# A change to a kernel

A Trainium2 kernel in Tile for eight cores. Each change is traced through the code before it is run; then its result is given, and at the end why.

## The inputs

From the reference program:

~~~python
kernel_name = 'mk_adj_ffn_d2_adj_r2_8b69b6'
~~~

The reference program's inputs, by name, type and shape, before any split over the cores:

~~~text
x: bfloat16 [32, 256, 128]
adj: bfloat16 [256, 256]
L0_gnn_bias_in: bfloat16 [256, 128]
L0_gnn_bias_out: bfloat16 [256, 128]
L0_gnn_gate_w_in: bfloat16 [128, 1]
L0_gnn_gate_b_in: bfloat16 [256, 1]
L0_gnn_gate_w_out: bfloat16 [128, 1]
L0_gnn_gate_b_out: bfloat16 [256, 1]
L0_gnn_loop_gate: bfloat16 [128, 1]
L0_ffn_U_i: bfloat16 [128, 128]
L0_ffn_V_i: bfloat16 [128, 128]
L0_ffn_b_i: bfloat16 [128]
L0_ffn_U_f: bfloat16 [128, 128]
L0_ffn_V_f: bfloat16 [128, 128]
L0_ffn_b_f: bfloat16 [128]
L0_ffn_U_c: bfloat16 [128, 128]
L0_ffn_V_c: bfloat16 [128, 128]
L0_ffn_b_c: bfloat16 [128]
L0_ffn_U_o: bfloat16 [128, 128]
L0_ffn_V_o: bfloat16 [128, 128]
L0_ffn_b_o: bfloat16 [128]
L1_gnn_W1: bfloat16 [256, 128]
L1_gnn_b1: bfloat16 [256]
L1_gnn_g1: bfloat16 [256]
L1_gnn_be1: bfloat16 [256]
L1_gnn_W2: bfloat16 [128, 256]
L1_gnn_b2: bfloat16 [128]
L1_gnn_g2: bfloat16 [128]
L1_gnn_be2: bfloat16 [128]
L1_ffn_Wg: bfloat16 [128, 8]
L1_ffn_bg: bfloat16 [8]
L1_ffn_W1: bfloat16 [8, 128, 512]
L1_ffn_b1: bfloat16 [8, 512]
L1_ffn_W2: bfloat16 [8, 512, 128]
L1_ffn_b2: bfloat16 [8, 128]
~~~

## The kernel

This version passes the check below.

~~~python
from contextlib import ExitStack
import concourse.bass as bass
import concourse.tile as tile
from concourse import mybir
from concourse.libnrt import PhysicalAddress, get_dma_mask_from_physical, logical_to_physical_core_id
from concourse.masks import make_identity
F32 = mybir.dt.float32
BF = mybir.dt.bfloat16
U32 = mybir.dt.uint32
ACT = mybir.ActivationFunctionType
ALU = mybir.AluOpType
AX = mybir.AxisListType
BYHAND = {mybir.EngineType.PE, mybir.EngineType.Activation, mybir.EngineType.DVE, mybir.EngineType.Pool}
L = 8
WARM = 20
G = 2
LNEXP = "natural_log_exp_and_others"
ARS = "abs_reciprocal_sqrt_and_small"
def input_shard_spec():
    return {"x": (("core_a", "core_b", "hbm"), None, None)}
def kernel(tc, ins, outs):
    nc = tc.nc
    out = outs[0]
    x = ins["x"]
    K = 256 // L
    N = K
    B = 4
    S2 = L // 2
    groups = [list(range(8))]
    with (
        tc.sbuf_pool(name="cst", bufs=1) as cp,
        tc.sbuf_pool(name="wrk", bufs=3) as wp,
        tc.sbuf_pool(name="bigp", bufs=1) as bp,
    ):
        ident = cp.tile([128, 128], BF, name="ident")
        make_identity(nc, ident[:])
        x_tm = cp.tile([128, 4, 2, 128], BF, name="x_tm")
        adj = cp.tile([128, 2, 256], BF, name="adj")
        w3k = cp.tile([128, 3], BF, name="w3k")
        gbb = cp.tile([128, 2, 2], BF, name="gbb")
        bias = cp.tile([128, 2, 2, 128], BF, name="bias")
        for c, eng in ((0, nc.sync), (1, nc.scalar)):
            eng.dma_start(out=x_tm[:, 2 * c:2 * c + 2].rearrange("p b h d -> p b (h d)"),
                          in_=x[2 * c:2 * c + 2, :, :].rearrange("b (p h) d -> p b (h d)", h=2))
        for i, nm in enumerate(("L0_gnn_gate_w_in", "L0_gnn_gate_w_out", "L0_gnn_loop_gate")):
            nc.sync.dma_start(out=w3k[:, i:i + 1], in_=ins[nm][:, :])
        nc.sync.dma_start(out=adj[:].rearrange("p h m -> p (h m)"), in_=ins["adj"][:, :].rearrange("(p h) m -> p (h m)", h=2))
        for i, nm in enumerate(("L0_gnn_gate_b_in", "L0_gnn_gate_b_out")):
            nc.sync.dma_start(out=gbb[:, i], in_=ins[nm][:, :].rearrange("(p h) o -> p (h o)", h=2))
        for i, nm in enumerate(("L0_gnn_bias_in", "L0_gnn_bias_out")):
            nc.sync.dma_start(out=bias[:, i].rearrange("p h d -> p (h d)"), in_=ins[nm][:, :].rearrange("(p h) d -> p (h d)", h=2))
        Uw = cp.tile([128, 3, 128], BF, name="Uw")
        Vw = cp.tile([128, 3, 128], BF, name="Vw")
        br = cp.tile([128, 128], BF, name="br")
        nc.gpsimd.memset(br[:], 0.0)
        for gi, gn in enumerate("cio"):
            nc.sync.dma_start(out=Uw[:, gi], in_=ins["L0_ffn_U_" + gn][:, :])
        for gi, gn in enumerate("cio"):
            nc.sync.dma_start(out=br[gi:gi + 1], in_=ins["L0_ffn_b_" + gn][:].rearrange("(o p) -> o p", o=1))
        for gi, gn in enumerate("cio"):
            nc.sync.dma_start(out=Vw[:, gi], in_=ins["L0_ffn_V_" + gn][:, :])
        rowB = cp.tile([48, 128], BF, name="rowB")
        for r0, n, ap in (
            (0, 2, ins["L1_gnn_g1"][:].rearrange("(r c) -> r c", c=128)),
            (2, 2, ins["L1_gnn_be1"][:].rearrange("(r c) -> r c", c=128)),
            (4, 1, ins["L1_gnn_g2"][:].rearrange("(r c) -> r c", c=128)),
            (5, 1, ins["L1_gnn_be2"][:].rearrange("(r c) -> r c", c=128)),
            (6, 32, ins["L1_ffn_b1"][:, :].rearrange("e (t c) -> (e t) c", c=128)),
        ):
            nc.sync.dma_start(out=rowB[r0:r0 + n, :], in_=ap)
        w1n = cp.tile([128, 2, 128], BF, name="w1n")
        nc.sync.dma_start(out=w1n[:], in_=ins["L1_gnn_W1"][:, :].rearrange("(h p) d -> p h d", p=128))
        w2n = cp.tile([128, 256], BF, name="w2n")
        nc.sync.dma_start(out=w2n[:], in_=ins["L1_gnn_W2"][:, :])
        wg = cp.tile([128, 8], BF, name="wg")
        nc.sync.dma_start(out=wg[:], in_=ins["L1_ffn_Wg"][:, :])
        bg = cp.tile([128, 8], BF, name="bg")
        nc.sync.dma_start(out=bg[:], in_=ins["L1_ffn_bg"][:].rearrange("(o e) -> o e", o=1).to_broadcast([128, 8]))
        eb2 = cp.tile([128, 128], BF, name="eb2")
        wdb = cp.tile([128, 8, 128], BF, name="wdb")
        ew1 = cp.tile([128, 8, 512], BF, name="ew1")
        ew2 = cp.tile([128, 8, 4, 128], BF, name="ew2")
        for e in range(0, 8, 4):
            nc.sync.dma_start(out=ew1[:, e:e + 4], in_=ins["L1_ffn_W1"][e:e + 4].rearrange("e d h -> d e h"))
            nc.sync.dma_start(out=ew2[:, e:e + 4], in_=ins["L1_ffn_W2"][e:e + 4].rearrange("e (t p) d -> p (e t) d", p=128))
        cmat = cp.tile([128, 128], BF, name="cmat")
        ocol = cp.tile([128, 1], BF, name="ocol")
        nc.vector.memset(ocol[:], 1.0 / 128)
        ones1 = cp.tile([128, 1], BF, name="ones1")
        nc.vector.memset(ones1[:], 1.0)
        omat = cp.tile([128, 128], BF, name="omat")
        nc.vector.memset(omat[:], 1.0 / 128)
        thr1 = cp.tile([128, 1], BF, name="thr1")
        nc.vector.memset(thr1[:], -(2.0 ** -14))
        epsc = cp.tile([128, 2], F32, name="epsc")
        nc.vector.memset(epsc[:, 0:1], 1e-5)
        nc.vector.memset(epsc[:, 1:2], 1.0)
        nc.scalar.preload_act_table_set(LNEXP)
        mhalf = cp.tile([128, 2], F32, name="mhalf")
        nc.gpsimd.memset(mhalf[:], -0.5)
        def rsq(dst, src):
            nc.scalar.activation(dst, src, ACT.Ln, bias=epsc[:, 0:1])
            nc.scalar.activation(dst, dst, ACT.Exp, scale=-0.5)
        def ars(dst, src):
            return nc.scalar.activation(dst, src, ACT.Abs_reciprocal_sqrt, bias=epsc[:, 0:1])
        x1T = bp.tile([128, 4, 2, 128], BF, name="x1T")
        x2T = bp.tile([128, 4, 2, 128], BF, name="x2T")
        hs = bp.tile([128, B, L, N], BF, name="hs")
        xls = bp.tile([128, B, L, N], BF, name="xls")
        sel = cp.tile([128, 3, N], BF, name="sel")
        nc.gpsimd.tensor_copy(sel[:], ident[:, 0:3].unsqueeze(2).to_broadcast([128, 3, N]))
        colsB = cp.tile([128, 48], F32, name="colsB")
        AhT = cp.tile([128, 2, 256], BF, name="AhT")
        w1T = cp.tile([128, 256], BF, name="w1T")
        w2T = cp.tile([128, 2, 128], BF, name="w2T")
        def spin(ps, n):
            for _ in range(n):
                nc.tensor.matmul(ps, lhsT=ident[:], rhs=x_tm[:, 0:2].rearrange("p b h d -> p (b h d)"), start=True, stop=True)
        with tc.psum_pool(name="psA", bufs=4) as pa, tc.psum_pool(name="psL", bufs=1) as pl, tc.sbuf_pool(name="lst", bufs=2) as lp:
            def pbank(shape, dt=F32):
                return pa.tile(shape, dt, name="pb", tag="pb")
            def xj(t, j):
                return t[:, j // 2, j % 2]
            gsls = [slice(2 * g, 2 * g + 2) for g in range(G)]
            adjT = cp.tile([128, 2, 256], BF, name="adjT")
            adjs = adj[:].rearrange("p h (q r) -> p h r q", r=2)
            xT = bp.tile([128, 8, 128], BF, name="xT")
            w3c = cp.tile([128, 3], BF, name="w3c")
            gb = cp.tile([128, 2, 3], F32, name="gb")
            nc.gpsimd.memset(gb[:], 0.0)
            nc.gpsimd.tensor_copy(gb[:, :, 0], gbb[:, 0])
            nc.gpsimd.tensor_copy(gb[:, :, 1], gbb[:, 1])
            st = wp.tile([128, 8, 6], F32, name="st")
            mv = wp.tile([128, 8, 2], F32, name="mv")
            rstd = wp.tile([128, 8], F32, name="rstd")
            nbias = wp.tile([128, 2, 4], F32, name="nbias")
            xn = bp.tile([128, 4, 2, 128], BF, name="xn")
            zg = [wp.tile([128, 2, 2, 3], F32, name=f"zg{g}") for g in range(G)]
            sg = [wp.tile([128, 2, 2, 3], F32, name=f"sg{g}") for g in range(G)]
            gs = [wp.tile([128, 2, 2], F32, name=f"gs{g}") for g in range(G)]
            x1 = bp.tile([128, 4, 2, 128], BF, name="x1")
            xl = bp.tile([128, 4, 2, 128], BF, name="xl")
            pxt = pbank([128, 8, 128], BF)
            pgp = pbank([128, 3, 32])
            pgs = [pgp[:, 1 + g, 0:16].rearrange("p (q c) -> p q c", c=4) for g in range(G)]
            pw = pgp[:, 0, 0:3]
            def stats(dst, agg, src, g):
                for q in range(4):
                    nc.vector.bn_stats(dst[:, q], xj(src, 4 * g + q))
                for q in range(4):
                    nc.vector.bn_aggr(agg[:, q], dst[:, q])
            def norm_tiles(dst, src, mvx, r, g, qs):
                for q in qs:
                    nc.vector.tensor_scalar(xj(dst, 4 * g + q), xj(src, 4 * g + q), mvx[:, q, 0:1], r[:, q:q + 1], ALU.subtract, ALU.mult)
            def norm_act(dst, src, mvx, r, g, qs):
                for q in qs:
                    nc.scalar.activation(xj(dst, 4 * g + q), xj(src, 4 * g + q), ACT.Identity, bias=nbias[:, g, q:q + 1], scale=r[:, q:q + 1])
            def nb(mvx, r, g):
                nc.vector.scalar_tensor_tensor(nbias[:, g], mvx[:, :, 0], -1.0, r, ALU.mult, ALU.mult)
            def zgate(g):
                nc.vector.tensor_tensor(zg[g][:].rearrange("p b h c -> p (b h) c"), pgs[g][:, :, 0:3],
                                        rstd[:, 4 * g:4 * g + 4].unsqueeze(2).to_broadcast([128, 4, 3]), ALU.mult)
                nc.vector.tensor_tensor(zg[g][:].rearrange("p b h c -> p b (h c)"), zg[g][:].rearrange("p b h c -> p b (h c)"),
                                        gb[:].rearrange("p h c -> p (h c)").unsqueeze(1).to_broadcast([128, 2, 6]), ALU.add)
            def agg_mm(g):
                p = pbank([128, 2, 2, 128])
                for nh in range(2):
                    for mh in range(2):
                        nc.tensor.matmul(p[:, nh], lhsT=adjT[:, mh, nh * 128:(nh + 1) * 128], rhs=xn[:, gsls[g], mh],
                                         start=(mh == 0), stop=(mh == 1))
                return p
            def sv(g, c):
                return sg[g][:, :, :, c].unsqueeze(3).to_broadcast([128, 2, 2, 128])
            def v_in(g, v):
                for b2 in range(2):
                    nc.gpsimd.tensor_tensor(v[:, b2], bias[:, 0], sg[g][:, b2, :, 0].unsqueeze(2).to_broadcast([128, 2, 128]), ALU.mult)
            def v_out(g, v):
                for b2 in range(2):
                    for h in range(2):
                        nc.scalar.activation(v[:, b2, h], bias[:, 1, h], ACT.Copy, scale=sg[g][:, b2, h, 1:2])
            def ln2(g):
                st2 = wp.tile([128, 4, 6], F32, name="st2")
                mv2 = wp.tile([128, 4, 2], F32, name="mv2")
                rstd2 = wp.tile([128, 4], F32, name="rstd2")
                stats(st2[:], mv2[:], x1, g)
                rsq(rstd2[:], mv2[:, :, 1])
                return mv2, rstd2
            def xl_T(g):
                pt = pbank([128, 2, 2, 128], BF)
                for q in range(4):
                    nc.tensor.transpose(pt[:, q // 2, q % 2], xj(xl, 4 * g + q), ident[:])
                return pt
            def xl_evac(g, pt, engs):
                for b2 in range(2):
                    dst = xls[:, 2 * g + b2].rearrange("p (s h) k -> p h k s", h=2)
                    src = pt[:, b2].rearrange("p h (k s) -> p h k s", s=S2)
                    if engs[b2] == "v":
                        nc.vector.tensor_copy(dst, src)
                    else:
                        nc.scalar.copy(dst, src)
            hw = cp.tile([128, 2, B, N], BF, name="hw")
            hst = cp.tile([128, B, N], BF, name="hst")
            cst = cp.tile([128, B, N], F32, name="cst")
            d0 = cp.tile([128, B, N, 2], F32, name="d0")
            io = cp.tile([128, B, 2, N, 2], F32, name="io")
            so = cp.tile([128, B, N, 2], F32, name="so")
            tnc = cp.tile([128, B, N], F32, name="tnc")
            for t in (hw, hst, cst, d0, io, so):
                nc.gpsimd.memset(t[:], 0.0)
            v = [[wp.tile([128, 2, 2, 128], BF, name=f"v{g}_{i}") for i in range(4)] for g in range(G)]
            order = ExitStack()
            order.enter_context(tc.manual_schedule(engines=BYHAND))
            nc.vector.tensor_scalar(cmat[:], ident[:], -1.0 / 128, None, ALU.add)
            for j in range(8):
                nc.tensor.transpose(pxt[:, j, :], xj(x_tm, j), ident[:])
            nc.tensor.matmul(pw, lhsT=cmat[:], rhs=w3k[:], start=True, stop=True)
            for g in range(G):
                stats(st[:, 4 * g:4 * g + 4], mv[:, 4 * g:4 * g + 4], x_tm, g)
                nc.scalar.copy(xT[:, 4 * g:4 * g + 4], pxt[:, 4 * g:4 * g + 4])
                if g == 0:
                    rsq(rstd[:, 0:4], mv[:, 0:4, 1])
            nc.scalar.copy(w3c[:], pw)
            rsq(rstd[:, 4:8], mv[:, 4:8, 1])
            for g in range(G):
                for q in range(4):
                    nc.tensor.matmul(pgs[g][:, q, 0:3], lhsT=xT[:, 4 * g + q, :], rhs=w3c[:], start=True, stop=True)
            pta = pbank([128, 2, 256], BF)
            for mh in range(2):
                for nh in range(2):
                    nc.tensor.transpose(pta[:, mh, nh * 128:(nh + 1) * 128], adjs[:, nh, mh], ident[:])
            norm_tiles(xn, x_tm, mv[:, 0:4], rstd[:, 0:4], 0, range(3))
            nb(mv[:, 4:8], rstd[:, 4:8], 1)
            zgate(0)
            zgate(1)
            nc.scalar.activation(sg[0][:], zg[0][:], ACT.Exp, scale=-1.0)
            norm_tiles(xn, x_tm, mv[:, 0:4], rstd[:, 0:4], 0, (3,))
            nc.scalar.activation(sg[1][:], zg[1][:], ACT.Exp, scale=-1.0)
            nc.scalar.copy(adjT[:], pta[:])
            norm_act(xn, x_tm, mv[:, 4:8], rstd[:, 4:8], 1, (0,))
            def sgr(g):
                nc.vector.tensor_scalar(sg[g][:], sg[g][:], 1.0, None, ALU.add)
                nc.vector.reciprocal(sg[g][:], sg[g][:])
                nc.vector.tensor_tensor(gs[g][:], sg[g][:, :, :, 0], sg[g][:, :, :, 1], ALU.add)
            sgr(0)
            v_in(0, v[0][0])
            v_out(0, v[0][1])
            ps = [pbank([128, 2, 2, 128])]
            spin(ps[0][:].rearrange("p b h d -> p (b h d)"), 3)
            pav = [agg_mm(0)]
            spin(ps[0][:].rearrange("p b h d -> p (b h d)"), 1)
            for k, i in enumerate((0, 1)):
                nc.tensor.matmul(ps[0][:], lhsT=ident[:], rhs=v[0][i][:], start=(k == 0), stop=True, skip_group_check=True)
            nc.vector.tensor_tensor(v[0][2][:], xn[:, gsls[0]], sv(0, 2), ALU.mult)
            sgr(1)
            norm_tiles(xn, x_tm, mv[:, 4:8], rstd[:, 4:8], 1, (1, 2, 3))
            pav.append(agg_mm(1))
            v_in(1, v[1][0])
            nc.gpsimd.tensor_tensor(v[1][2][:], xn[:, gsls[1]], sv(1, 2), ALU.mult)
            v_out(1, v[1][1])
            for b2 in range(2):
                for h in range(2):
                    nc.vector.scalar_tensor_tensor(v[0][3][:, b2, h], pav[0][:, h, b2], gs[0][:, b2, h:h + 1], v[0][2][:, b2, h], ALU.mult, ALU.add)
            for b2 in range(2):
                for h in range(2):
                    nc.scalar.activation(v[1][3][:, b2, h], pav[1][:, h, b2], ACT.Copy, scale=gs[1][:, b2, h:h + 1])
            ps.append(pbank([128, 2, 2, 128]))
            for b2 in range(2):
                nc.tensor.matmul(ps[0][:, b2], lhsT=ident[:], rhs=v[0][3][:, b2], start=False, stop=True, skip_group_check=True)
            for k, i in enumerate((1, 0, 3, 2)):
                nc.tensor.matmul(ps[1][:], lhsT=ident[:], rhs=v[1][i][:], start=(k == 0), stop=(k == 3))
            def x1_of(g):
                nc.vector.scalar_tensor_tensor(x1[:, gsls[g]], ps[g][:], 0.0, x_tm[:, gsls[g]], ALU.max, ALU.add)
            x1_of(0)
            l0 = ln2(0)
            x1_of(1)
            nb(l0[0], l0[1][:], 0)
            norm_act(xl, x1, *l0, 0, (0, 1))
            l1 = ln2(1)
            nc.scalar.preload_act_table_set("sigmoid_and_others")
            norm_tiles(xl, x1, *l0, 0, (2, 3))
            pt0 = xl_T(0)
            norm_tiles(xl, x1, *l1, 1, range(4))
            xl_evac(0, pt0, "aa")
            xl_evac(1, xl_T(1), "vv")
            def gx(p, b, s, a):
                nc.tensor.matmul(p[:, :, a], lhsT=br[:], rhs=sel[:, :, a], start=True, stop=True)
                for gi in range(3):
                    nc.tensor.matmul(p[:, gi, a], lhsT=Uw[:, gi], rhs=xls[:, b, s, 0:N - a.start], start=False, stop=True, skip_group_check=True)
            def gh(p, hin, a):
                for gi in range(3):
                    nc.tensor.matmul(p[:, gi, a], lhsT=Vw[:, gi], rhs=hin[:, a], start=False, stop=True, skip_group_check=True)
            def gact(p, b, a):
                nc.scalar.activation(d0[:, b, a, 1], p[:, 0, a], ACT.Tanh)
                nc.scalar.activation(io[:, b, :, a, 0], p[:, 1:3, a], ACT.Sigmoid)
            def scan(b, a):
                nc.vector.tensor_tensor_scan(so[:, b, a].rearrange("p n t -> p (n t)"), d0[:, b, a].rearrange("p n t -> p (n t)"),
                                             io[:, b, 0, a].rearrange("p n t -> p (n t)"), 0.0, ALU.mult, ALU.add)
                nc.scalar.activation(tnc[:, b, a], so[:, b, a, 1], ACT.Tanh)
            def hout(b, h, a, wout):
                nc.vector.tensor_tensor(h[:, a], io[:, b, 1, a, 0], tnc[:, b, a], ALU.mult)
                if wout:
                    nc.gpsimd.tensor_tensor(io[:, b, 0, :, 1], h, so[:, b, :, 1], ALU.mult)
            def x2_add(eng, b, s0, s1):
                eng.tensor_tensor(
                    x2T[:, b].rearrange("p h (k s) -> p h k s", s=S2)[:, :, :, s0:s1],
                    hs[:, b].rearrange("p (s h) k -> p h k s", h=2)[:, :, :, s0:s1],
                    x1T[:, b].rearrange("p h (k s) -> p h k s", s=S2)[:, :, :, s0:s1], ALU.add)
            steps = [(-(i // L), i % L) if i < 0 else (0, i) for i in range(-WARM, L)]
            deg = wp.tile([128, 2], F32, name="deg")
            dg = wp.tile([128, 2, 128], F32, name="dg")
            dgs = wp.tile([128, 2], F32, name="dgs")
            dinv = cp.tile([128, 2], F32, name="dinv")
            An = wp.tile([128, 2, 256], BF, name="An")
            anT = wp.tile([128, 2, 256], F32, name="anT")
            w1c = wp.tile([128, 2, 128], BF, name="w1c")
            wm = wp.tile([128, 2], F32, name="wm")
            gpm = cp.tile([128, 2, 3], F32, name="gpm")
            def prep_pool():
                av = anT[:].rearrange("p h (q r) -> p h r q", r=2)
                nc.gpsimd.memset(eb2[:], 0.0)
                nc.sync.dma_start(out=eb2[0:8], in_=ins["L1_ffn_b2"][:, :])
                yield
                nc.gpsimd.memset(wdb[:, :, 8:128], 0.0)
                yield
                nc.gpsimd.tensor_copy(anT[:], adj[:])
                yield
                for h in range(2):
                    nc.gpsimd.tensor_tensor(av[:, h, h], av[:, h, h], ident[:], ALU.add)
                    yield
                    nc.gpsimd.tensor_tensor(dg[:, h], adjs[:, h, h], ident[:], ALU.mult)
                    yield
            def prep():
                for g in range(G):
                    pt = pbank([128, 4, 128], BF)
                    for q in range(4):
                        nc.tensor.transpose(pt[:, q], xj(x1, 4 * g + q), ident[:])
                    for b in range(2):
                        nc.vector.tensor_copy(x1T[:, 2 * g + b], pt[:, 2 * b:2 * b + 2])
                        yield
                for h in range(2):
                    nc.vector.tensor_reduce(deg[:, h:h + 1], adj[:, h], AX.X, ALU.add)
                    yield
                nc.vector.tensor_reduce(dgs[:], dg[:], AX.X, ALU.add)
                pcs = pbank([128, 2])
                for mh in range(2):
                    for nh in range(2):
                        nc.tensor.matmul(pcs[:, mh:mh + 1], lhsT=adjs[:, nh, mh], rhs=ones1[:], start=(nh == 0), stop=(nh == 1))
                yield
                nc.vector.tensor_tensor(deg[:], deg[:], pcs[:], ALU.add)
                nc.vector.scalar_tensor_tensor(deg[:], deg[:], 1.0, dgs[:], ALU.add, ALU.subtract)
                nc.gpsimd.tensor_tensor(dinv[:], deg[:], mhalf[:], ALU.pow)
                yield
                pc2 = pbank([128, 48], BF)
                nc.tensor.transpose(pc2[:, 0:38], rowB[0:38, :], ident[0:38, 0:38])
                nc.vector.tensor_copy(colsB[:, 0:38], pc2[:, 0:38])
                nc.vector.tensor_copy(gpm[:, 0, 0:2], pc2[:, 0:2])
                nc.vector.tensor_copy(gpm[:, 0, 2:3], pc2[:, 4:5])
                yield
                nc.vector.tensor_reduce(wm[:], w1n[:], AX.X, ALU.add)
                yield
                nc.vector.tensor_scalar(wm[:], wm[:], 1.0 / 128, None, ALU.mult)
                for h in range(2):
                    nc.vector.tensor_scalar(w1c[:, h], w1n[:, h], wm[:, h:h + 1], None, ALU.subtract)
                yield
                pt = pbank([128, 4, 128], BF)
                for h in range(2):
                    nc.tensor.transpose(pt[:, h], w1c[:, h], ident[:])
                    nc.tensor.transpose(pt[:, 2 + h], w2n[:, h * 128:(h + 1) * 128], ident[:])
                nc.vector.tensor_scalar(An[:, 0], anT[:, 0], dinv[:, 0:1], None, ALU.mult)
                yield
                nc.vector.tensor_copy(w1T[:].rearrange("p (h c) -> p h c", h=2), pt[:, 0:2])
                nc.vector.tensor_copy(w2T[:], pt[:, 2:4])
                yield
                nc.vector.tensor_scalar(An[:, 1], anT[:, 1], dinv[:, 1:2], None, ALU.mult)
                yield
                Ans = An[:].rearrange("p h (q r) -> p h r q", r=2)
                pt = pbank([128, 2, 256], BF)
                for mh in range(2):
                    for nh in range(2):
                        nc.tensor.transpose(pt[:, mh, nh * 128:(nh + 1) * 128], Ans[:, nh, mh], ident[:])
                yield
                for mh in range(2):
                    nc.vector.tensor_scalar(AhT[:, mh], pt[:, mh], dinv[:, mh:mh + 1], None, ALU.mult)
                nc.vector.tensor_scalar(gpm[:, 1], gpm[:, 0], -1.0, None, ALU.mult)
            chunks, pool_chunks = prep(), prep_pool()
            pss = [pl.tile([128, 3, N], F32, name=f"ps{b}") for b in range(B)]
            slots = [(idx, b, s, slice(q, N)) for idx, (q, s) in enumerate(steps) for b in range(B)]
            T = len(slots)
            def hbuf(idx, b):
                if idx >= WARM:
                    return hs[:, b, steps[idx][1]]
                return hst[:, b] if idx == WARM - 1 else hw[:, idx % 2, b]
            def s_gx(k):
                if k < T:
                    idx, b, s, a = slots[k]
                    gx(pss[b], b, s, a)
            def s_gact(k):
                if k < T:
                    idx, b, s, a = slots[k]
                    gact(pss[b], b, a)
            def s_hout(k):
                idx, b, s, a = slots[k]
                hout(b, hbuf(idx, b), a, k + B < T)
                if idx == WARM - 1:
                    nc.gpsimd.tensor_copy(cst[:, b], so[:, b, :, 1])
                if k + B < T:
                    gh(pss[b], hbuf(idx, b), slots[k + B][3])
            adds = [(b, i, i + 1) for i in range(3) for b in range(B)]
            for k in range(2):
                s_gx(k)
                s_gact(k)
            for k in (2, 3, 4):
                s_gx(k)
            for k in range(T):
                idx, b, s, a = slots[k]
                scan(b, a)
                if k:
                    s_hout(k - 1)
                s_gact(k + 2)
                s_gx(k + B + 1)
                if b == B - 1:
                    next(pool_chunks, None)
                    if idx < WARM:
                        next(chunks, None)
                if idx >= WARM + 2 and b % 2 == 0 and adds and adds[0][2] * 2 <= idx - WARM:
                    x2_add(nc.vector, *adds.pop(0))
            s_hout(T - 1)
            for ad in adds:
                x2_add(nc.vector, *ad)
            for _ in chunks:
                pass
            nc.scalar.preload_act_table_set(ARS)
            order.close()
        def exchange(mine, every):
            with tc.collective(replica_groups=groups, shared_outs=[every], sems=1) as cc:
                (recv,) = cc.sems
                cc.remote_dma_broadcast_einops(every, mine, remote_sem=recv, repeat="R p f -> S p R f")
                cc.wait_inc(recv, 16, acquire=[every])
        acc = bp.tile([128, 8, 128], F32, name="acc")
        x2f = x2T[:].rearrange("p b h q -> p (b h q)")
        t3 = [bp.tile([128, 512], BF, name=f"t3_{c}") for c in range(2)]
        with (
            tc.psum_pool(name="psC", bufs=1) as pd,
            tc.psum_pool(name="psC2", bufs=4) as pc_,
        ):
            h1 = [[pd.tile([128, 2, 256], F32, name=f"h1_{i}{c}") for c in range(2)] for i in range(2)]
            tup = wp.tile([128, 2, 3], F32, name="tup")
            nc.gpsimd.memset(tup[:], 1.0)
            sq = bp.tile([128, 4, 2, 128], BF, name="sq")
            mu2 = wp.tile([128, 2, 8], F32, name="mu2")
            rs2 = wp.tile([128, 8], F32, name="rs2")
            ysb = [bp.tile([128, 2, 256], BF, name=f"ysb{b}") for b in range(4)]
            stb = wp.tile([128, 2, 2, 6], F32, name="stb")
            okf = wp.tile([1, 1], U32, name="okf")
            chk = bp.tile([128, 2, 2, B, N], F32, name="chk")
            chs = bp.tile([128, 2, 2, B, N], BF, name="chs")
            nc.gpsimd.memset(chk[:], 0.0)
            def local_c(s0, check=False):
                for g in range(2):
                    if s0 == S2 - 1:
                        nc.vector.tensor_tensor(
                            x2T[:, 2 * g:2 * g + 2].rearrange("p b h (k s) -> p b h k s", s=S2)[:, :, :, :, s0],
                            hs[:, 2 * g:2 * g + 2].rearrange("p b (s h) k -> p b h k s", h=2)[:, :, :, :, s0],
                            x1T[:, 2 * g:2 * g + 2].rearrange("p b h (k s) -> p b h k s", s=S2)[:, :, :, :, s0], ALU.add)
                    else:
                        for b in (2 * g, 2 * g + 1):
                            x2_add(nc.vector, b, s0, S2)
                for g in range(2):
                    nc.vector.tensor_tensor(sq[:, 2 * g:2 * g + 2], x2T[:, 2 * g:2 * g + 2], x2T[:, 2 * g:2 * g + 2], ALU.mult)
                pv = pc_.tile([128, 2, 8], F32, name="pv", tag="pb")
                pys = []
                def py_mm(b):
                    py = pc_.tile([128, 2, 256], F32, name="py", tag="pb")
                    for h in range(2):
                        nc.tensor.matmul(py[:, h], lhsT=x2T[:, b, h], rhs=w1T[:], start=True, stop=True)
                    pys.append(py)
                def pv_mm(src, i):
                    for j in range(8):
                        nc.tensor.matmul(pv[:, i, j:j + 1], lhsT=src[:, j // 2, j % 2], rhs=ocol[:], start=True, stop=True)
                pv_mm(x2T, 0)
                py_mm(0)
                pv_mm(sq, 1)
                py_mm(1)
                py_mm(2)
                nc.vector.tensor_copy(mu2[:, 0], pv[:, 0])
                nc.vector.tensor_tensor(mu2[:, 1], mu2[:, 0], mu2[:, 0], ALU.mult)
                nc.vector.tensor_tensor(rs2[:], pv[:, 1], mu2[:, 1], ALU.subtract)
                ars(rs2[:], rs2[:])
                py_mm(3)
                for b in (0, 2):
                    for h in range(2):
                        nc.vector.tensor_scalar(ysb[b][:, h], pys[b][:, h], rs2[:, 2 * b + h:2 * b + h + 1], None, ALU.mult)
                        nc.scalar.activation(ysb[b + 1][:, h], pys[b + 1][:, h], ACT.Copy, scale=rs2[:, 2 * b + h + 2:2 * b + h + 3])
                for c in range(2):
                    for i in range(2):
                        for b in (2 * c, 2 * c + 1):
                            for h in range(2):
                                nc.tensor.matmul(h1[i][c][:, b % 2], lhsT=ysb[b][:, h, i * 128:(i + 1) * 128], rhs=AhT[:, h],
                                                 start=(h == 0), stop=(h == 1))
                        if c == 0 and i == 0 and check:
                            pk = check_sum1()
                        nc.vector.bn_stats(stb[:, i, c], h1[i][c][:])
                        if c == 0 and i == 0 and check:
                            check_sum2(pk)
                for i in range(2):
                    nc.vector.bn_aggr(tup[:, i, 1:3], stb[:, i].rearrange("p a c -> p (a c)"))
            def check_sq():
                hend, cend = hs[:, :, L - 1, 0:N - 1], so[:, :, 0:N - 1, 1]
                nc.gpsimd.tensor_tensor(chk[:, 0, 0, :, 1:N], hend, hst[:, :, 1:N], ALU.subtract)
                nc.gpsimd.tensor_tensor(chk[:, 0, 1, :, 1:N], cend, cst[:, :, 1:N], ALU.subtract)
                nc.gpsimd.tensor_copy(chk[:, 1, 0, :, 1:N], hend)
                nc.gpsimd.tensor_copy(chk[:, 1, 1, :, 1:N], cend)
                nc.gpsimd.tensor_tensor(chs[:], chk[:], chk[:], ALU.mult)
            def check_sum1():
                pk = pc_.tile([1, 2 * B * N], F32, name="pk", tag="pb")
                nc.tensor.matmul(pk[:], lhsT=ones1[:], rhs=chs[:, 0].rearrange("p a g n -> p (a g n)"), start=True, stop=False)
                nc.tensor.matmul(pk[:], lhsT=thr1[:], rhs=chs[:, 1].rearrange("p a g n -> p (a g n)"), start=False, stop=True)
                return pk
            def check_sum2(pk):
                tot = wp.tile([1, 1], F32, name="tot")
                nc.vector.tensor_reduce(tot[:], pk[:], AX.X, ALU.add)
                nc.vector.tensor_scalar(okf[:], tot[:], 0.0, None, ALU.is_le)
            def ok():
                return nc.values_load(okf[0:1, 0:1], min_val=0, max_val=1)
            def repass():
                nc.gpsimd.tensor_copy(hst[:, :, 1:N], hs[:, :, L - 1, 0:N - 1])
                nc.gpsimd.tensor_copy(cst[:, :, 1:N], so[:, :, 0:N - 1, 1])
                nc.gpsimd.tensor_tensor(io[:, :, 0, :, 1], hst[:], cst[:], ALU.mult)
                hc = [hst[:, b] for b in range(B)]
                a = slice(0, N)
                for s in range(L):
                    for b in range(B):
                        p = pc_.tile([128, 3, N], F32, name="ps", tag="pb")
                        gx(p, b, s, a)
                        gh(p, hc[b], a)
                        gact(p, b, a)
                        scan(b, a)
                    hc = [hs[:, b, s] for b in range(B)]
                    for b in range(B):
                        hout(b, hc[b], a, s < L - 1)
            check_sq()
            with tc.manual_schedule(engines=BYHAND):
                local_c(S2 - 1, True)
            with tc.If(ok() == 0, preferred_fallthrough_block=False):
                repass()
                check_sq()
                check_sum2(check_sum1())
                with tc.If(ok() == 0, preferred_fallthrough_block=False):
                    with tc.For_i(0, K - 1):
                        repass()
                local_c(0)
            order = ExitStack()
            order.enter_context(tc.manual_schedule(engines={mybir.EngineType.PE}))
            warm = wp.tile([128, 1], F32, name="warm")
            ars(warm[:], tup[:, 0, 2:3])
            ev1 = wp.tile([128, 8, 6], F32, name="ev1")
            exchange(tup[:].rearrange("p a c -> p (a c)"), ev1[:])
            mvb = wp.tile([128, 2, 2], F32, name="mvb")
            for i in range(2):
                nc.vector.bn_aggr(mvb[:, i], ev1[:, :, 3 * i:3 * i + 3])
            r1 = wp.tile([128, 2], F32, name="r1")
            sc1 = wp.tile([128, 2, 2], F32, name="sc1")
            sh1 = wp.tile([128, 2], F32, name="sh1")
            ars(r1[:], mvb[:, :, 1])
            nc.vector.tensor_tensor(sc1[:], r1[:].unsqueeze(1).to_broadcast([128, 2, 2]), gpm[:, :, 0:2], ALU.mult)
            nc.vector.scalar_tensor_tensor(sh1[:, 0:1], mvb[:, 0, 0:1], sc1[:, 1, 0:1], colsB[:, 2:3], ALU.mult, ALU.add)
            nc.vector.scalar_tensor_tensor(sh1[:, 1:2], mvb[:, 1, 0:1], sc1[:, 0, 1:2], colsB[:, 3:4], ALU.mult, ALU.subtract)
            hr = [[bp.tile([128, 2, 256], BF, name=f"hr{i}{c}") for c in range(2)] for i in range(2)]
            for c in range(2):
                nc.scalar.activation(hr[0][c][:], h1[0][c][:], ACT.Relu, bias=sh1[:, 0:1], scale=sc1[:, 0, 0:1])
                nc.vector.tensor_scalar(hr[1][c][:], h1[1][c][:], sc1[:, 0, 1:2], sh1[:, 1:2], ALU.mult, ALU.max)
            po = []
            stc = wp.tile([128, 2, 6], F32, name="stc")
            for c in range(2):
                p = pc_.tile([128, 2, 2, 128], F32, name="po", tag="pb")
                for i in range(2):
                    nc.tensor.matmul(p[:], lhsT=w2T[:, i], rhs=hr[i][c][:], start=(i == 0), stop=(i == 1))
                nc.vector.bn_stats(stc[:, c], p[:].rearrange("p b h q -> p (b h q)"))
                po.append(p)
            for c in range(2):
                pa2 = pc_.tile([128, 4, 128], F32, name="pa2", tag="pb")
                for j4 in range(4):
                    nc.tensor.matmul(pa2[:, j4], lhsT=x2f[:, (4 * c + j4) * 128:(4 * c + j4 + 1) * 128], rhs=ident[:],
                                     start=(j4 == 0), stop=True, skip_group_check=True)
                nc.scalar.copy(acc[:, 4 * c:4 * c + 4], pa2[:])
            tu2 = wp.tile([128, 3], F32, name="tu2")
            nc.gpsimd.memset(tu2[:], 1.0)
            nc.vector.bn_aggr(tu2[:, 1:3], stc[:].rearrange("p a c -> p (a c)"))
            ev2 = wp.tile([128, 8, 3], F32, name="ev2")
            exchange(tu2[:], ev2[:])
            mvc = wp.tile([128, 2], F32, name="mvc")
            nc.vector.bn_aggr(mvc[:], ev2[:].rearrange("p a c -> p (a c)"))
            r2 = wp.tile([128, 1], F32, name="r2")
            sc2 = wp.tile([128, 2], F32, name="sc2")
            sh2 = wp.tile([128, 1], F32, name="sh2")
            ars(r2[:], mvc[:, 1:2])
            nc.vector.tensor_tensor(sc2[:], r2[:].to_broadcast([128, 2]), gpm[:, :, 2], ALU.mult)
            nc.vector.scalar_tensor_tensor(sh2[:], mvc[:, 0:1], sc2[:, 1:2], colsB[:, 5:6], ALU.mult, ALU.add)
            nc.vector.tensor_scalar(t3[0][:], po[0][:].rearrange("p b h q -> p (b h q)"), sc2[:, 0:1], sh2[:], ALU.mult, ALU.add)
            nc.scalar.activation(t3[1][:], po[1][:].rearrange("p b h q -> p (b h q)"), ACT.Identity, bias=sh2[:], scale=sc2[:, 0:1])
        every = [bp.tile([128, 8, 256], BF, name=f"every{b}") for b in range(4)]
        obs = [every[b][:, 0].rearrange("p (j d) -> p j d", j=2) for b in range(4)]
        wd = bp.tile([128, 8, 8], F32, name="wd")
        xn4f = bp.tile([128, 1024], BF, name="xn4")
        with (
            tc.psum_pool(name="psM2", bufs=4) as pm2,
            tc.psum_pool(name="psM", bufs=2) as pm,
            tc.sbuf_pool(name="moe", bufs=3) as mp,
        ):
            wdT = wp.tile([128, 8, 128], BF, name="wdT")
            sq2 = bp.tile([128, 1024], BF, name="sq2")
            rs3 = bp.tile([128, 1024], F32, name="rs3")
            iot = cp.tile([128, 8], F32, name="iot")
            nc.gpsimd.iota(iot[:], [[1, 8]], base=0, channel_multiplier=0, allow_small_or_imprecise_dtypes=True)
            def norm():
                pxs = [pm2.tile([128, 512], F32, name="pxe", tag="pm2") for _ in range(2)]
                pvs = [pm2.tile([128, 512], F32, name="pve", tag="pm2") for _ in range(2)]
                for c in range(2):
                    nc.tensor.matmul(pxs[c][:], lhsT=cmat[:], rhs=x2f[:, 512 * c:512 * c + 512], start=True, stop=False)
                spin(pvs[0][:], 4)
                for c in range(2):
                    nc.tensor.matmul(pxs[c][:], lhsT=cmat[:], rhs=t3[c][:], start=False, stop=True)
                nc.scalar.activation(sq2[:, 0:512], pxs[0][:], ACT.Square)
                nc.scalar.activation(sq2[:, 512:1024], pxs[1][:], ACT.Square)
                spin(pvs[0][:], 2)
                for c in range(2):
                    sl = slice(512 * c, 512 * c + 512)
                    nc.tensor.matmul(pvs[c][:], lhsT=omat[:], rhs=sq2[:, sl], start=True, stop=True)
                    la = ars(rs3[:, sl], pvs[c][:])
                    nc.vector.tensor_tensor(xn4f[:, sl], pxs[c][:], rs3[:, sl], ALU.mult)
                with tc.issue_after(la.ins):
                    nc.scalar.preload_act_table_set("gelu_and_others")
            def gating():
                plg = pm2.tile([128, 8, 8], F32, name="plg", tag="pm2")
                for j in range(8):
                    nc.tensor.matmul(plg[:, j], lhsT=xn4f[:, j * 128:(j + 1) * 128], rhs=wg[:], start=True, stop=True)
                lg = wp.tile([128, 8, 8], F32, name="lg")
                nc.vector.tensor_tensor(lg[:], plg[:], bg[:].unsqueeze(1).to_broadcast([128, 8, 8]), ALU.add)
                m8 = wp.tile([128, 8, 8], F32, name="m8")
                i8 = wp.tile([128, 8, 8], U32, name="i8")
                for j in range(8):
                    nc.vector.max(m8[:, j], lg[:, j])
                for j in range(8):
                    nc.vector.max_index(i8[:, j], m8[:, j], lg[:, j])
                if8 = wp.tile([128, 8, 2], F32, name="if8")
                nc.vector.tensor_copy(if8[:], i8[:, :, 0:2])
                w12 = wp.tile([128, 8, 2], F32, name="w12")
                nc.vector.tensor_tensor(w12[:, :, 0], m8[:, :, 0], m8[:, :, 1], ALU.subtract)
                nc.scalar.activation(w12[:, :, 0], w12[:, :, 0], ACT.Tanh, scale=0.5)
                nc.vector.tensor_scalar(w12[:, :, 1], w12[:, :, 0], -0.5, 0.5, ALU.mult, ALU.add)
                nc.vector.tensor_scalar(w12[:, :, 0], w12[:, :, 0], 0.5, 0.5, ALU.mult, ALU.add)
                eq = wp.tile([128, 8, 8], F32, name="eq")
                iob = iot[:].unsqueeze(1).to_broadcast([128, 8, 8])
                for t in range(2):
                    dst = wd if t == 0 else eq
                    nc.vector.tensor_tensor(dst[:], iob, if8[:, :, t].unsqueeze(2).to_broadcast([128, 8, 8]), ALU.is_equal)
                    nc.vector.tensor_tensor(dst[:], dst[:], w12[:, :, t].unsqueeze(2).to_broadcast([128, 8, 8]), ALU.mult)
                nc.vector.tensor_tensor(wd[:], wd[:], eq[:], ALU.add)
                nc.vector.tensor_copy(wdb[:, :, 0:8], wd[:])
            def wd_T():
                pwt = pm2.tile([128, 8, 128], BF, name="pwt", tag="pm2")
                for j in range(8):
                    nc.tensor.transpose(pwt[:, j], wdb[:, j], ident[:])
                nc.vector.tensor_copy(wdT[:], pwt[:])
            def to_acc(c, lhs, rhs):
                pac = pm2.tile([128, 4, 128], F32, name="pac", tag="pm2")
                for j4 in range(4):
                    nc.tensor.matmul(pac[:, j4], lhsT=lhs(j4), rhs=rhs, start=(j4 == 0), stop=True, skip_group_check=True)
                nc.vector.tensor_tensor(acc[:, c * 4:c * 4 + 4], acc[:, c * 4:c * 4 + 4], pac[:], ALU.add)
            def mm1(e, t, o, n, hsb):
                p = pm.tile([128, 1024], F32, name="pm1", tag="pm1")
                if e == 0 and t == 0:
                    spin(p[:, 0:512], 4)
                for c in range(0, n, 512):
                    w = min(512, n - c)
                    nc.tensor.matmul(p[:, c:c + w], lhsT=ew1[:, e, t * 128:(t + 1) * 128], rhs=xn4f[:, o + c:o + c + w], start=True, stop=True)
                nc.scalar.activation(hsb[:, t, 0:n], p[:, 0:n], ACT.Gelu, bias=colsB[:, 6 + e * 4 + t:7 + e * 4 + t])
            def mm2(e, t, o, n, hsb, p2):
                nj = n // 128
                if t == 0:
                    p2 += [pm2.tile([128, min(4, nj - k), 128], F32, name="pm2", tag="pm2") for k in range(0, nj, 4)]
                for j in range(nj):
                    nc.tensor.matmul(p2[j // 4][:, j % 4], lhsT=hsb[:, t, j * 128:(j + 1) * 128], rhs=ew2[:, e, t],
                                     start=(t == 0 and j % 4 == 0), stop=True, skip_group_check=True)
                for j in range(nj) if t == 3 else ():
                    jj = o // 128 + j
                    dst = obs[jj // 2][:, jj % 2] if e == 7 else acc[:, jj]
                    nc.vector.scalar_tensor_tensor(dst, p2[j // 4][:, j % 4], wd[:, jj, e:e + 1], acc[:, jj], ALU.mult, ALU.add)
            norm()
            work = [(e, 0, 1024) for e in range(5)] + [(e, 0, 768) for e in (5, 6, 7)] + [(e, 768, 256) for e in (5, 6, 7)]
            todo = []
            for e, o, n in work:
                hsb = mp.tile([128, 4, n], BF, name=f"hsb{n}")
                p2 = []
                for t in range(4):
                    mm1(e, t, o, n, hsb)
                    if e == 0 and t == 0:
                        gating()
                    if e == 0 and t in (1, 2):
                        to_acc(t - 1, lambda j: t3[t - 1][:, j * 128:(j + 1) * 128], ident[:])
                    if e == 1 and t == 2:
                        wd_T()
                    if e == 2 and t < 2:
                        to_acc(t, lambda j: wdT[:, 4 * t + j], eb2[:])
                    todo.append((e, t, o, n, hsb, p2))
                    if len(todo) > 2:
                        mm2(*todo.pop(0))
            for m in todo:
                mm2(*m)
            order.close()
        ov = out[:, :, :].rearrange("(r b) (p h) d -> p r b (h d)", r=8, h=2)
        with tc.collective(replica_groups=groups, shared_outs=[t[:, 1:8] for t in every], sems=4) as cc:
            for arm in tc.SwitchCoreId([mybir.EngineType.Pool, mybir.EngineType.SP]):
                rank = arm.logical % 8
                def phys(r):
                    return logical_to_physical_core_id(arm.logical - rank + r, arm.node_id_4, trn_type="TRN2")
                def mask(r):
                    return get_dma_mask_from_physical(phys(r), phys(0))
                if rank == 0:
                    cc.wait_entry_barrier(synchronizes=[])
                    total = sum(mask(r).bit_count() for r in range(1, 8))
                    for b in range(4):
                        cc.wait_inc(cc.sems[b], total, acquire=[every[b][:, 1:8]])
                        nc.sync.dma_start(out=ov[:, :, b], in_=every[b][:])
                else:
                    dst = PhysicalAddress.from_phys(phys(0), node_id=arm.pa.node_id)
                    for b in range(4):
                        cc.remote_dma(every[b][:, rank], every[b][:, 0], remote_sem=cc.sems[b], pid=dst.pnc,
                                      routing_id=arm.pa.rid, dma_engine_mask=mask(rank))
~~~

## The check

Each version is built for the chip and then run in the instruction-level simulator with its race detector on. The run must end, and the outputs must be finite and agree with the reference within bounds. A version can fail by a data race, a semaphore race, a deadlock, NaN or inf, wrong values, a read of memory that it has not written, or a refusal by the build. The simulator fills memory that was never written with NaN and refuses most reads of bytes that still belong to an earlier tile. Tile gives a tile its slot at its first write; tiles of one tag take their slots in the order in which the code first writes them, while other ready work may be reordered; a deadlock over slots is found when the kernel is built. The race detector takes semaphore waits and drains, with what follows from them, as order. Queue order serves between TensorE's matmuls and transposes, except in the row-tile case below; on another engine it does not order a compute instruction's write after an earlier compute instruction's read, whatever the distance. It also counts as data races, when nothing orders them, two engines on one PSUM bank and 32-partition quadrant, reads included; two matmuls from different row tiles of one tiling mode into one bank and quadrant; and two Pool instructions in which different Q7 cores both read or both write the same 16 partitions, the cores being counted from each operand's start partition. A wait on an engine's compute instruction covers its earlier compute instructions. Most reads of SBUF or PSUM bytes last written under another tensor's name are refused, padding included.

## Change 1, to the kernel above

~~~diff
--- before.py
+++ after.py
@@ -398,6 +398,9 @@
                 if k < T:
                     idx, b, s, a = slots[k]
                     gact(pss[b], b, a)
+            def s_scan(k):
+                idx, b, s, a = slots[k]
+                scan(b, a)
             def s_hout(k):
                 idx, b, s, a = slots[k]
                 hout(b, hbuf(idx, b), a, k + B < T)
@@ -406,25 +409,35 @@
                 if k + B < T:
                     gh(pss[b], hbuf(idx, b), slots[k + B][3])
             adds = [(b, i, i + 1) for i in range(3) for b in range(B)]
-            for k in range(2):
+            def side(idx):
+                if idx < 3:
+                    return
+                if idx < WARM:
+                    next(chunks, None)
+                elif adds and adds[0][2] * 2 <= idx - WARM:
+                    x2_add(nc.vector, *adds.pop(0))
+            for k in range(B):
                 s_gx(k)
                 s_gact(k)
-            for k in (2, 3, 4):
-                s_gx(k)
-            for k in range(T):
-                idx, b, s, a = slots[k]
-                scan(b, a)
-                if k:
-                    s_hout(k - 1)
-                s_gact(k + 2)
-                s_gx(k + B + 1)
-                if b == B - 1:
-                    next(pool_chunks, None)
-                    if idx < WARM:
-                        next(chunks, None)
-                if idx >= WARM + 2 and b % 2 == 0 and adds and adds[0][2] * 2 <= idx - WARM:
-                    x2_add(nc.vector, *adds.pop(0))
-            s_hout(T - 1)
+            for idx in range(len(steps)):
+                k = B * idx
+                s_gx(k + 4)
+                s_gx(k + 5)
+                s_scan(k)
+                s_scan(k + 1)
+                s_scan(k + 2)
+                s_hout(k)
+                s_gx(k + 6)
+                s_scan(k + 3)
+                s_hout(k + 1)
+                s_gx(k + 7)
+                side(idx)
+                s_hout(k + 2)
+                side(idx) if idx >= WARM else None
+                s_hout(k + 3)
+                for b in range(B):
+                    s_gact(k + B + b)
+                next(pool_chunks, None)
             for ad in adds:
                 x2_add(nc.vector, *ad)
             for _ in chunks:
~~~

### Trace

1. The hunks, in diff order.
 - Hunk 1 adds `s_scan(k)`, which unpacks `slots[k]` and calls `scan(b, a)`. It touches `so`, `d0`, `io` and `tnc` for one batch.
 - Hunk 2a adds `side(idx)`: nothing for idx < 3, one `prep` chunk for 3..19, and at most one `x2_add` per call from idx 20 on.
 - Hunk 2b changes the prologue to gx and gact for slots 0..3 (before: gx for 0..4, gact for 0 and 1).
 - Hunk 2c replaces the slot-by-slot loop by a loop over 28 steps with four batches each: four scans, four houts, four gx for the next step, then four gacts. `pool_chunks` moves to the end of the step. The trailing `s_hout(T - 1)` goes.
 - No tile, tag, shape or semaphore is new.

2. Index ranges. WARM = 20 and L = 8, so `steps` has 28 entries and T = 112. The first trip (idx 0, k = 0) issues gx for 4..7, scan and hout for 0..3, gact for 4..7. A middle trip, idx 13, has k = 52: gx 56..59, scan and hout 52..55, gact 56..59. The last, idx 27, has k = 108: gx and gact of 112..115 do nothing because of `if k < T`, and scan and hout cover 108..111. `s_scan` and `s_hout` have no guard but never pass 111. The removed `s_hout(T - 1)` is covered by `s_hout(k + 3)` at k = 108. Every slot gets each stage exactly once.

3. Could `gx` for k+4 destroy gates not yet read? Slot k+4 uses the same `pss[b]` as slot k. `gx` starts with `lhsT=br[:] ... start=True`, which overwrites the addressed columns and clears that bank's bits. The readers of slot k are the two activations in `gact`. For slots 0..3 they stand in the prologue, before `s_gx(4)`; for k >= 4 they stand at the end of the previous step. The write-after-read edge from ACT to PE therefore points the right way, and automatic tracking of the tile supplies the wait. The scan reads `d0` and `io`, not PSUM, so gx before scan loses nothing.

4. Is each accumulation complete and in order? At k = 0, `s_gx(4)` precedes `s_hout(0)`, whose `gh` targets slot 4. `s_gx(5)` precedes `s_hout(1)`; `s_gx(6)` precedes `s_hout(2)`; `s_gx(7)` precedes `s_hout(3)`. Each `gh` with `start=False` lands after its own start matmul. The Trainium skill's PSUM page says that a first_mm clears the whole bank in the touched quadrants, so another start in between would be fatal. `pss[0..3]` are separate tiles, each padded to a bank, and only batch b's gx issues a start in bank b. The `prep` transposes use `pbank` tiles in the other four banks. The column range also agrees: `gh(..., slots[k + B][3])` is the range gx used for that slot.

5. Do the gacts see the finished sum? `s_gact(k + B + b)` follows all four houts, so it follows `gh` for its slot. Skipping any `gh` would have meant wrong values, and none is skipped. For slots 0..3 there is no `gh`, as in a start from zero h.

6. Single-buffered per-batch state. `d0`, `io`, `so` and `tnc` hold one copy per b. gact for slot 4 writes `d0[:, 0, a, 1]` and `io[:, 0, :, a, 0]`; their readers for slot 0 are the scan (DVE) and the hout multiply with `io[:, b, 1, a, 0]` (DVE), both earlier in the text. `so` of slot 0 is read by Tanh, by the Pool product into `io[:, b, 0, :, 1]` and at idx 19 by the `cst` copy. Scan of slot 4 comes only in the next step. Three scans now precede `s_hout(k)`, but they are for batches 1 and 2, disjoint from batch 0's `so` and `tnc`. The Pool product for slot 0 precedes scan of slot 4, which reads it.

7. The growing column range. At idx 3 to 4, q goes from 3 to 2. Slot 16 reads `hin[:, 2:32]` from hw of idx 3, where column 2 was never produced. `nc.gpsimd.memset(t[:], 0.0)` over `hw`, `hst`, `d0`, `io`, `so` wrote it. The parity `idx % 2` holds: hout of idx 2 overwrites hw[0] after idx 0's `gh` and Pool reads in text order. In this loop `hst` is written at idx 19 only and kept for `check_sq`.

8. Do the `prep` chunks run out too late? The yields count 4 (x1T), 2 (deg), then one each after pcs, dinv, pc2, wm, w1c, An[0], w1T/w2T, An[1], transposes: 15 yields, so 16 calls finish the generator. `side` makes 17 calls for idx 3..19. x1T is complete by idx 6, well ahead of its first reader at idx 22. The later `for _ in chunks` finds nothing, which is harmless.

9. Is `dg` written before it is reduced? The reduce stands behind the sixth yield, so it runs on the seventh call, idx 9. `prep_pool` writes `dg[:, 1]` on its seventh call, end of idx 6. Before the change both met at idx 6, with Pool first. Moving Pool to the step's end would have been dangerous without the delay of three steps; `if idx < 3: return` closes it. `anT` is complete at idx 5, and An[0] reads it on call 12, idx 14.

10. The x2 additions. At idx 22, `adds[0][2] * 2 <= 2` admits i = 0, which reads hs steps 0 and 1, written at idx 20 and 21. Two calls per step take b = 0, 1 at idx 22 and b = 2, 3 at idx 23. At idx 24, i = 1 reads steps 2 and 3, written by idx 23. At idx 26, i = 2 reads steps 4 and 5, written by idx 25. All twelve are popped by idx 27, and `local_c(S2 - 1, ...)` adds steps 6 and 7. No unwritten part of `hs` is read.

11. Deadlock over queues or slots? PE, ACT, DVE and Pool follow text order, and every dependency found above points backwards in the text, so no cycle of waits arises. In `psA`, each prep tile's readers come no later than the next chunk or two: the w1T/w2T tile of call 11 or 12 is read by the following call, before the last transpose tile. The `prep` sequence is unchanged and no reader of an old tile sits behind the allocation that needs its slot.

12. Races and hardware rules. PE and ACT alternate on bank b with true dependencies both ways: gact then gx, `gh` then gact. DVE reads only `pbank` banks in this span. Pool operands all start at partition 0, so each Q7 core stays on its own partitions. Tanh and Sigmoid remain in the loaded sigmoid set; the ARS preload follows the last Tanh. No new operand appears.

13. Weighing. The riskiest access is `gx` of slot k+4 ahead of scan k. It is closed by `s_gact` for slot k standing earlier, at the end of the previous step or in the prologue. Next is the read of `dg`, closed by the delayed start of `side`. Nothing found leads to a failure, so the forecast is that the version passes.

Verdict before the run: it passes the check (chance of passing: 93 in 100).

### Result

The version passed the check.

## Why change 1 passed

A near version read memory that it had not written, or went out of bounds:

~~~text
concourse.bass_interp.WorkerFailure: Worker process crashed during simulation: 1 (exit code 1), 2 (exit code 1), 3 (exit code 1), 4 (exit code 1), 5 (exit code 1), 6 (exit code 1), 7 (exit code 1), 8 (exit code 1)
Worker 1 raised RuntimeError: Attempt to read data for sbuf tensor dg_404 (id: 79) accessed memory that's partially uninitialized
(The other workers' errors are in this exception's `raised`, and on stderr.)
~~~

From that version to this one:

~~~diff
--- before.py
+++ after.py
@@ -411,4 +411,6 @@
             adds = [(b, i, i + 1) for i in range(3) for b in range(B)]
             def side(idx):
+                if idx < 3:
+                    return
                 if idx < WARM:
                     next(chunks, None)
~~~

The riskiest place is the read of `dg` in `nc.vector.tensor_reduce(dgs[:], dg[:], AX.X, ALU.add)`. `prep_pool` writes `dg[:, 0]` on its fifth call and `dg[:, 1]` on its seventh. With one call at the end of each step, those are the ends of idx 4 and idx 6. The reduce runs on the seventh `next(chunks, None)`.

The change puts `side(idx)` before `next(pool_chunks, None)` within a step. In the near version, without `if idx < 3: return`, the seventh chunk falls at idx 6 and is written in the code before the Pool write of `dg[:, 1]`. Half the tile is then unwritten, which matches "sbuf tensor dg_404 ... partially uninitialized". Tile derives dependencies from accesses in code order, so a later write cannot feed an earlier read.

With the return, the first chunk falls at idx 3 and the seventh at idx 9, after both writes. In the kernel before the change both seventh calls fell at idx 6 too, but `next(pool_chunks, None)` stood ahead of `next(chunks, None)`. The deciding rule comes from the code's order, and the message confirms it.

On a chip. No chip run of this version is shown, and a pass in the simulator leaves that open.

The trace in hindsight. The forecast was right. Step 9 decided it: reduce on the seventh call at idx 9, `dg[:, 1]` at the end of idx 6, with `if idx < 3: return` named as the guard. The near run confirms that account. Step 6 is false in a detail: "Three scans now precede `s_hout(k)`, but they are for batches 1 and 2"; the three are for batches 0, 1 and 2, and batch 0's is the one that `s_hout(k)` needs. Recounting gives 15 yields, 17 chunk calls and twelve additions, as stated. The pass settles the doubts over `gx` ahead of the scan, over slots and over `hs` reads for the simulator.

To carry over. When side work from two generators is moved within a software-pipelined loop, count the call on which one writes a tile and the other reads it, and compare both the step and the order inside that step.
